# A change to a kernel

A Trainium2 kernel in raw Bass. Each change is traced through the code before it is run; then its result is given, and at the end why.

## The inputs

From the reference program:

~~~python
kernel_name = 'mk_adaln_d1_jaxref_r4_e501ff'
_drawn_inputs = setup_inputs
def setup_inputs(seed: int=0):
    np.random.seed(seed)
    _w = jnp.asarray
    def _L0_attn_setup():
        import jax, jax.numpy as jnp
        import numpy as np
        N_HEAD = 16
        key = jax.random.key(seed)
        k1, k2, k3 = jax.random.split(key, 3)
        B, T, C = (4, 512, 512)
        x = jax.random.normal(k1, (B, T, C), dtype=jnp.float32)
        W_attn = jax.random.normal(k2, (3 * C, C), dtype=jnp.float32) * 0.02
        W_proj = jax.random.normal(k3, (C, C), dtype=jnp.float32) * 0.02
        return {'x': x, 'W_attn': W_attn, 'W_proj': W_proj}
    _L0_attn_in = _L0_attn_setup()
    def _L0_ffn_setup():
        import jax, jax.numpy as jnp
        import numpy as np
        B, P = (32, 64)
        DIMS = [512, 1024, 1024, 512]
        key = jax.random.key(seed)
        ks = jax.random.split(key, 7)
        def lin(k, fan_out, fan_in):
            s = 1.0 / np.sqrt(fan_in)
            return jax.random.uniform(k, (fan_out, fan_in), jnp.float32, -s, s)
        return {'classifier_input': jax.random.normal(ks[0], (B, P, DIMS[0]), jnp.float32), 'W1': lin(ks[1], DIMS[1], DIMS[0]), 'b1': jax.random.uniform(ks[2], (DIMS[1],), jnp.float32, -0.02, 0.02), 'W2': lin(ks[3], DIMS[2], DIMS[1]), 'b2': jax.random.uniform(ks[4], (DIMS[2],), jnp.float32, -0.02, 0.02), 'W3': lin(ks[5], DIMS[3], DIMS[2]), 'b3': jax.random.uniform(ks[6], (DIMS[3],), jnp.float32, -0.02, 0.02)}
    _L0_ffn_in = _L0_ffn_setup()
    _L0_c = _w((lambda *s: np.random.randn(*s).astype(np.float32) * 0.05)(8, 512))
    _L0_wmod = _w((lambda *s: np.random.randn(*s).astype(np.float32) * 0.05)(512, 6 * 512) * 512 ** (-0.5))
    _d = {'L0_attn_x': _L0_attn_in['x'], 'L0_attn_W_attn': _L0_attn_in['W_attn'], 'L0_attn_W_proj': _L0_attn_in['W_proj'], 'L0_ffn_W1': _L0_ffn_in['W1'], 'L0_ffn_b1': _L0_ffn_in['b1'], 'L0_ffn_W2': _L0_ffn_in['W2'], 'L0_ffn_b2': _L0_ffn_in['b2'], 'L0_ffn_W3': _L0_ffn_in['W3'], 'L0_ffn_b3': _L0_ffn_in['b3'], 'L0_c': _L0_c, 'L0_wmod': _L0_wmod}
    _x0 = _d['L0_attn_x']
    _d['L0_attn_x'] = jax.random.normal(jax.random.fold_in(jax.random.key(seed), 1), (8, 512, 512), dtype=_x0.dtype)
    del _x0
    return _d
def setup_inputs(seed=0):
    import zlib
    import numpy as np
    out = dict(_drawn_inputs(seed))
    spreads = {}
    factors = {'L0_attn_W_attn': 8.0,
     'L0_attn_W_proj': 8.0,
     'L0_ffn_W1': 10.56,
     'L0_ffn_b1': 64.0,
     'L0_ffn_b2': 64.0,
     'L0_ffn_b3': 63.723,
     'L0_ffn_W2': 2.973}
    for name, (base, spread) in spreads.items():
        noise = np.random.default_rng([zlib.crc32(name.encode()), seed]).standard_normal(out[name].shape)
        drawn = base * np.exp(spread * noise) if base else spread * noise
        out[name] = jnp.asarray(drawn.astype(out[name].dtype))
    for name, factor in factors.items():
        out[name] = (out[name] * factor).astype(out[name].dtype)
    return out
~~~

## The kernel

This version passes the check below. Parts that the changes do not touch are left out, as marked.

~~~python
from contextlib import ExitStack
import concourse.bass as bass
from concourse import mybir
F32 = mybir.dt.float32
F32R = mybir.dt.float32r
F16 = mybir.dt.float16
BF16 = mybir.dt.bfloat16
ALU = mybir.AluOpType
ACT = mybir.ActivationFunctionType
AX = mybir.AxisListType
P = 128
B, T, C = 8, 512, 512
H, D = 16, 32
F = 1024
NC_ = C // P
NF = F // P
NT = T // P
PAIRS = H // 2
GROUPS = H // 4
UNITS = 5
SOFTMAX_SCALE = float(D) ** -0.5
P_SHIFT = 12 * 0.6931471805599453
MASKED = -1e30
EPS = 1e-5
GATE_FLOOR = 0.25
VW = 3 * D + 1
TERMS = ((0, 0), (0, 1), (1, 0))
def f32(ap):
    return ap.bitcast(F32)
def wait_apart(engine, sem, value, held):
    engine.wait_ge(*held)
    engine.wait_ge(sem, value)
class Memory:
    def __init__(self, nc, ctx):
        self.nc, self.ctx = nc, ctx
    def sb(self, name, shape, dt=F32):
        return self.ctx.enter_context(self.nc.sbuf_tensor(name, shape, dt))
    def banks(self, name, n):
        return [self.ctx.enter_context(self.nc.psum_tensor(f"{name}{i}", [P, 512], F32)) for i in range(n)]
    def sem(self, name):
        return self.ctx.enter_context(self.nc.semaphore(name))
def build(nc, x, wqkv_t, wproj_t, w1_t, b1_c, w2_t, b2_c, w3_t, b3, c_t, wmod, attn_dram, gate_dram, out):
    with ExitStack() as ctx:
        mem = Memory(nc, ctx)
# ... lines 45 to 62 left out
def setup(nc, ident, mod_cols, wqkv, mask_qk, mask_kq, ident_bf, wqkv_t, c_t, wmod, gate_dram):
    SIX = 6 * C
    GATES = (2, 5)
    with ExitStack() as ctx:
        mem = Memory(nc, ctx)
# ... lines 68 to 83 left out
        with nc.Block() as block:
            @block.sync
            def _(sp):
                sp.dma_start(cc[:], c_t.rearrange("(c p) b -> p c b", p=P)).then_inc(c_in, 16)
                for c in range(NC_):
                    sp.dma_start(raw[:, c, :], wqkv_t[c * P:(c + 1) * P, :]).then_inc(raw_in[c], 16)
                for c in range(NC_):
                    sp.dma_start(wm[:, c, :], wmod[c * P:(c + 1) * P, :]).then_inc(wm_in[c], 16)
                sp.wait_ge(gate_step, 5)
                sp.dma_start(gate_dram.rearrange("b (g n) -> b g n", g=2), gates[:]).then_inc(gates_out, 16)
                sp.wait_ge(gates_out, 16)
            @block.gpsimd
            def _(pool):
                nc.gpsimd.memset(ident[:], 0.0).then_inc(pool_step, 1)
                nc.gpsimd.memset(ident_bf[:], 0.0).then_inc(pool_step, 1)
                nc.gpsimd.memset(mask_qk[:], 0.0).then_inc(pool_step, 1)
                nc.gpsimd.memset(mask_kq[:], 0.0).then_inc(pool_step, 1)
                pool.wait_ge(pool_step, 4)
                for m in (ident, ident_bf):
                    nc.gpsimd.affine_select(out=m[:], in_=m[:], compare_op=ALU.not_equal, fill=1.0, base=0,
# ... lines 104 to 109 left out
            def _(act):
                act.wait_ge(c_in, 16)
                nc.scalar.activation(silu[:], cc[:], ACT.Exp, scale=-1.0).then_inc(exp_done, 1)
                for c in range(NC_):
                    act.wait_ge(raw_in[c], 16)
                    nc.scalar.copy(wqkv[:, 0, c, :], raw[:, c, :]).then_inc(w_hi, 1)
                for j, plus in ((0, 0.0), (1, 1.0), (3, 0.0), (4, 1.0)):
                    act.wait_ge(mod_mm, j + 1)
                    nc.scalar.activation(rows[:, j * C:(j + 1) * C], psum[j][0:B, :], ACT.Identity, bias=plus)\
                        .then_inc(rows_done, 1)
            @block.vector
            def _(dve):
# ... lines 122 to 125 left out
                dve.wait_ge(silu_step, 2)
                nc.vector.tensor_tensor(silu[:], silu[:], cc[:], ALU.mult).then_inc(silu_step, 1)
                for c in range(NC_):
                    dve.wait_ge(w_hi, c + 1)
# ... lines 130 to 135 left out
                g = rows[:].rearrange("b (s j n) -> b s j n", s=2, j=3)[:, :, 2, :]
                nc.vector.tensor_scalar(sign[:], g, 0.0, 2.0, ALU.is_ge, ALU.mult).then_inc(gate_step, 1)
                nc.vector.scalar_tensor_tensor(out=flip[:], in0=g, scalar=-1.0, in1=g, op0=ALU.mult, op1=ALU.max)\
                    .then_inc(gate_step, 1)
# ... lines 140 to 142 left out
                dve.wait_ge(gate_step, 4)
                nc.vector.tensor_tensor(gates[:], sign[:], flip[:], ALU.mult).then_inc(gate_step, 1)
                dve.wait_ge(col_mm, 1)
                nc.vector.tensor_copy(mod_cols[:].rearrange("p s j b -> p (s j b)"), psum[6][:, 0:4 * NC_ * B])
# ... lines 147 to 165 left out
BY_QUERY = ((0, 0, 3, 0), (1, 0, 2, 0), (1, 0, 0, 384), (2, 1, 3, 0), (3, 1, 2, 0), (3, 1, 0, 384),
            (4, 0, 1, 0), (4, 1, 1, 256))
BY_KEY = ((0, 0, 0, 0), (1, 0, 3, 0), (1, 0, 1, 128), (2, 1, 0, 0), (3, 1, 3, 0), (3, 1, 1, 128),
          (4, 0, 2, 0), (4, 1, 2, 256))
LO_ON_POOL = (0, 1, 3, 4)
LO_ON_DVE = (2,)
def diagonals(bank, u, by_key):
    first = {t: col if by_key else col + P * t for u2, _, t, col in (BY_KEY if by_key else BY_QUERY) if u2 == u}
    if u in (0, 2):
        at = list(first.values())[0]
        return bank[:, at:at + P]
    if u == 4:
        at = 0 if by_key else P
        return bank[:].rearrange("p (h n) -> p h n", h=2)[:, :, at:at + P]
    at = min(first.values())
    return bank[:, at:at + 2 * P].rearrange("p (h n) -> p h n", h=2)
def mask_for(mask, u):
    return mask[:] if u in (0, 2) else mask[:].unsqueeze(1).broadcast_to([P, 2, P])
TURN, QK, V = "turn", "qk", "v"
def qk(f):
    return [(QK, f, c) for c in range(NC_)]
def values(g, t):
    return [(V, g, t, i) for i in range(2)]
NEXT_FROM = 4
SEQUENCE = [(TURN, c) for c in range(NC_)] + qk(0) + qk(1) + qk(2) + qk(3) + values(0, 0) + values(0, 1) \
    + values(0, 2) + qk(4) + values(0, 3) + qk(5) + qk(6) + qk(7) \
    + values(1, 0) + values(1, 1) + values(1, 2) + values(1, 3)
STATS_AT = [(0, 3), (1, 0), (1, 1), (1, 3)]
NORM_AT = [(2, 3), (3, 0), (3, 1), (3, 3)]
PER_SLOT = (6, 6, 6, 6, 6, 7, 7, 8)
SLOT_ORDER = [(NEXT_FROM + i) % PAIRS for i in range(PAIRS)]
WORK = {p: [[] for _ in range(UNITS)] for p in SLOT_ORDER}
# ... lines 198 to 201 left out
def last_item(item):
    return item[0] == TURN or item[-1] == (NC_ - 1 if item[0] == QK else 1)
def unit_of(item):
    return item if item[0] == TURN else item[:-1]
ORDER = [unit_of(i) for i in SEQUENCE if last_item(i)]
LIN = len(ORDER)
assert LIN % 2 == 0
def attention(nc, mem, x, wqkv, ident, mask_qk, mask_kq, ident_bf, mod_cols, attn_dram):
# ... lines 210 to 214 left out
    minus_half = mem.sb("minus_half", [P, NT])
    mod_now = mem.sb("mod_now", [P, 2 * NC_])
    full = mem.sb("full", [P, 2, T])
    h = mem.sb("h_parts", [P, 2, NC_, T], F32R)
    qk_parts = mem.sb("qk_parts", [P, 2, 2, 2, T], F32R)
# ... lines 220 to 222 left out
    max_rows = mem.sb("max_rows", [2 * NT, 2, P], F32R)
    prob = mem.sb("prob", [P, UNITS, 512])
    prob_hi = mem.sb("prob_hi", [P, 2, UNITS, 512], F16)
    prob_lo = mem.sb("prob_lo", [P, 2, UNITS, 512], F16)
    o_sum = mem.sb("o_sum", [P, 2, NT, 2, D])
    o_rcp = mem.sb("o_rcp", [P, 2, NT, 2, 1])
    o = mem.sb("o_rows", [P, 2, NT, P])
    score_bank, key_bank, lin_bank = mem.banks("score", 2), mem.banks("key_score", 2), mem.banks("lin", 2)
    o_bank, turn_bank = mem.banks("o_bank", 1)[0], mem.banks("turn", 1)[0]
    x_in = [mem.sem(f"x_in{t}") for t in range(NT)]
    aggr_done, var_ready, rstd_ready, x_norm, mod_ready = (
        mem.sem(n) for n in ("aggr_done", "var_ready", "rstd_ready", "x_norm", "mod_ready"))
    lin_done, lin_act, lin_taken = (mem.sem(n) for n in ("lin_done", "lin_act", "lin_taken"))
    v_mid_ready, v_split = (mem.sem(n) for n in ("v_mid_ready", "v_split"))
    stack_in = [mem.sem(f"stack_in{g}") for g in range(GROUPS)]
    score_done, score_taken, max_hi, turn_done, turn_taken = (
        mem.sem(n) for n in ("score_done", "score_taken", "max_hi", "turn_done", "turn_taken"))
    max_in = [mem.sem(f"max_in{p}") for p in range(PAIRS)]
    key_done, prob_ready, lo_dve, lo_pool, pv_done, o_taken, o_scaled, consts, ones_ready = (
        mem.sem(n) for n in ("key_done", "prob_ready", "lo_dve", "lo_pool", "pv_done", "o_taken", "o_scaled",
                             "consts", "ones_ready"))
    o_out = [mem.sem(f"o_out{g}") for g in range(2)]
    LIN_CREDITS, SCORE_CREDITS, KEY_CREDITS, PV_CREDITS, SCALED_CREDITS, V_CREDITS = 2, 2, 2, 4, 2, 2
    O_CREDITS = 1
    STACK_DMAS = 3 * 4
    V_UNITS = 2 * NT
    def lin_no(n, unit):
        return LIN * n + ORDER.index(unit)
    def lin_bank_of(unit):
        return lin_bank[ORDER.index(unit) % 2]
    def v_no(n, g, t):
        return V_UNITS * n + NT * g + t
    def v_before(g, t):
        place = ORDER.index((V, g, t))
        return max([NT * o[1] + o[2] + 1 for i, o in enumerate(ORDER[:place]) if o[0] == V and (place - i) % 2 == 0],
                   default=0)
    def unit_no(b, p, u):
        return PAIRS * UNITS * b + UNITS * p + u
    def behind(b, p, lag, first):
        if p < lag:
            return None if first else (b - 1, p - lag + PAIRS)
        return (b, p - lag) if p - lag < PAIRS else None
    def work(b, p, u, more):
        if p >= PAIRS or (p >= NEXT_FROM and not more):
            return ()
        return [(b + 1 if p >= NEXT_FROM else b, item) for item in WORK[p][u]]
    def before_first():
        return [item for p in range(NEXT_FROM, PAIRS) for step in WORK[p] for item in step]
    TAIL = 4
    def over_batches(engine, slot):
        for p in range(PAIRS):
            slot(0, p, True, True)
        with engine.Fori(1, B - 1) as b:
            for p in range(PAIRS):
                slot(b, p, False, True)
        for p in range(PAIRS + TAIL):
            slot(B - 1, p, False, False)
    with nc.Block() as block:
        @block.sync
        def _(sp):
            def load_x(n):
                for t in range(NT):
                    sp.dma_start(xt[:, t, :], x[n, t * P:(t + 1) * P, :]).then_inc(x_in[t], 16)
            def load_stack(n, g):
                sp.wait_ge(lin_taken, LIN_CREDITS + lin_no(n, (QK, 2 * g + 1)) + 1)
                for block_row, (q_part, k_part) in enumerate(((0, 0), (1, 0), (0, 1))):
                    for j in range(4):
                        src = f32(qk_parts[32 * j:32 * j + 32, g % 2, :, :, :]).rearrange("p s l n -> p (s l) n")
                        step = 2 + k_part - q_part
                        sp.dma_start(f32(stack[32 * block_row:32 * block_row + 32, :, 4 * g + j, :]),
                                     src[:, q_part:q_part + step + 1:step, :]).then_inc(stack_in[g], 16)
            def after_item(n, item):
                if item[0] == QK and item[1] % 2 and last_item(item):
                    load_stack(n, item[1] // 2)
# ... lines 297 to 301 left out
            def slot(b, p, first, more):
                if p == 0 and more:
                    wait_apart(sp, lin_done, lin_no(b, (TURN, NC_ - 1)) + 1, (o_out[0], 16))
                    load_x(b + 1)
                for u in range(UNITS):
                    for n, item in work(b, p, u, more):
                        after_item(n, item)
                    done = behind(b, p, 4, first)
                    if u == 1 and done and done[1] % 2:
                        g = done[1] // 2
                        wait_apart(sp, o_scaled, SCALED_CREDITS + PAIRS * done[0] + done[1] + 1, (o_out[0], 16))
                        cols = slice(g * P, (g + 1) * P)
                        sp.dma_start(attn_dram[done[0], :, cols].rearrange("(t p) n -> p t n", p=P),
                                     o[:, g % 2]).then_inc(o_out[g % 2], 16)
            over_batches(sp, slot)
            for g in range(2):
                sp.wait_ge(o_out[g], 16 + 16 * B * GROUPS // 2)
        @block.gpsimd
        def _(pool):
            nc.gpsimd.memset(minus_half[:], -0.5).then_inc(consts, 1)
            pool.wait_ge(consts, 1)
            pool.sem_inc(lo_pool, len(LO_ON_POOL))
            pool.sem_inc(o_scaled, SCALED_CREDITS)
            def inverse_deviation(n):
                pool.wait_ge(var_ready, n + 1)
                nc.gpsimd.tensor_tensor(rstd[:], var_eps[:], minus_half[:], ALU.pow).then_inc(rstd_ready, 1)
            inverse_deviation(0)
            pool.wait_ge(rstd_ready, 1)
            nc.gpsimd.memset(f32(stack[3 * D:3 * D + 2, 1, :, :]), 1.0).then_inc(ones_ready, 1)
            pool.wait_ge(ones_ready, 1)
            nc.gpsimd.memset(v[:, :, :, 3 * D:VW], 1.0).then_inc(ones_ready, 1)
            pool.wait_ge(ones_ready, 2)
            def v_lowest(n, item):
                if item[0] != V or not last_item(item):
                    return
                g, t = item[1:3]
                hs = slice(g * H // 2, (g + 1) * H // 2)
                rest = full[:, ORDER.index((V, g, t)) % 2, 0:C // 2].rearrange("p (h d) -> p h d", d=D)
                pool.wait_ge(v_mid_ready, v_no(n, g, t) + 1)
                nc.gpsimd.tensor_tensor(v[:, t, hs, 0:D], rest, v[:, t, hs, 2 * D:3 * D], ALU.subtract)\
                    .then_inc(v_split, 1)
            for item in before_first():
                v_lowest(0, item)
            def slot(b, p, first, more):
                for u in range(UNITS):
                    key = behind(b, p, 2, first)
                    if key and u in LO_ON_POOL:
                        pool.wait_ge(prob_ready, KEY_CREDITS + unit_no(*key, u) + 1)
                        nc.gpsimd.tensor_tensor(prob_lo[:, key[1] % 2, u, :], prob[:, u, :],
                                                prob_hi[:, key[1] % 2, u, :], ALU.subtract).then_inc(lo_pool, 1)
                    done = behind(b, p, 4, first)
                    if u == 0 and done:
                        n, q = done
                        pool.wait_ge(o_taken, O_CREDITS + H * n + 2 * q + 2)
                        g = q // 2
                        if q % 2 == 0:
                            pool.wait_ge(o_out[g % 2], 16 + 16 * (GROUPS // 2 * n + g // 2))
                        nc.gpsimd.tensor_tensor(
                            o[:, g % 2, :, q % 2 * 2 * D:(q % 2 + 1) * 2 * D].rearrange("p t (h d) -> p t h d", h=2),
                            o_sum[:, q % 2], o_rcp[:, q % 2].to_broadcast([P, NT, 2, D]), ALU.mult)\
                            .then_inc(o_scaled, 1)
                    for n, item in work(b, p, u, more):
                        v_lowest(n, item)
                    if p == 2 and u == 1 and more:
                        inverse_deviation(b + 1)
            over_batches(pool, slot)
        @block.scalar
        def _(act):
            act.sem_inc(prob_ready, KEY_CREDITS)
            act.sem_inc(turn_taken, 1)
            act.sem_inc(max_in[PAIRS - 1], 32)
            def modulate(n, c):
                if c == 0:
                    act.wait_ge(mod_ready, n + 1)
                    act.wait_ge(v_split, V_CREDITS + V_UNITS * n)
                if c >= 2:
                    act.wait_ge(lin_taken, LIN_CREDITS + lin_no(n, (TURN, c - 2)) + 1)
                for made in (full[:, c % 2, :], h[:, 0, c, :]):
                    last = nc.scalar.activation(made, lin_bank_of((TURN, c))[:], ACT.Identity,
                                                scale=mod_now[:, NC_ + c:NC_ + c + 1], bias=mod_now[:, c:c + 1])
                last.then_inc(lin_act, 1)
            def qk_hi(f):
                nc.scalar.copy(qk_parts[:, f // 2 % 2, f % 2, 0, :], lin_bank_of((QK, f))[:]).then_inc(lin_act, 1)
            def v_high_parts(n, g, t):
                def heads(ap):
                    return ap.rearrange("p (h d) -> p h d", d=D)
                hs = slice(g * H // 2, (g + 1) * H // 2)
                nc.scalar.copy(v[:, t, hs, D:2 * D], heads(lin_bank_of((V, g, t))[:, 0:C // 2])).then_inc(lin_act, 1)
                act.wait_ge(lin_taken, LIN_CREDITS + lin_no(n, (V, g, t)) + 1)
                nc.scalar.copy(v[:, t, hs, 2 * D:3 * D], heads(full[:, ORDER.index((V, g, t)) % 2, 0:C // 2]))\
                    .then_inc(v_mid_ready, 1)
            def after_item(n, item, very_first=False):
                if not last_item(item):
                    return
                unit = unit_of(item)
                if item[0] == QK and item[1] % 2 == 0 and not (very_first and item[1] < 4):
                    g = item[1] // 2
                    act.wait_ge(stack_in[(g - 2) % GROUPS], 16 * STACK_DMAS * (n + 1 if g >= 2 else n))
                act.wait_ge(lin_done, lin_no(n, unit) + 1)
                if item[0] == TURN:
                    modulate(n, item[1])
                elif item[0] == QK:
                    qk_hi(item[1])
                else:
                    v_high_parts(n, item[1], item[2])
            for item in before_first():
                after_item(0, item, very_first=True)
            def slot(b, p, first, more):
                for u in range(UNITS):
                    key = behind(b, p, 2, first)
                    if key:
                        n, q = key
                        bank = key_bank[(UNITS * q + u) % 2]
                        act.wait_ge(key_done, unit_no(n, q, u) + 1)
                        if u == 0:
                            act.wait_ge(pv_done, PV_CREDITS + H * n + 2 * (q - 2) + 2)
                        nc.scalar.activation(prob_hi[:, q % 2, u, :], bank[:], ACT.Exp, scale=SOFTMAX_SCALE,
                                             bias=P_SHIFT)
                        if u in LO_ON_DVE:
                            act.wait_ge(lo_dve, len(LO_ON_DVE) * (PAIRS * n + q) + LO_ON_DVE.index(u) + 1)
                        else:
                            act.wait_ge(lo_pool, len(LO_ON_POOL) * (PAIRS * n + q) + LO_ON_POOL.index(u) + 1)
                        nc.scalar.activation(prob[:, u, :], bank[:], ACT.Exp, scale=SOFTMAX_SCALE, bias=P_SHIFT)\
                            .then_inc(prob_ready, 1)
                    turned = behind(b, p, 1, first)
                    if u == 2 and turned:
                        n, q = turned
                        act.wait_ge(turn_taken, 1 + PAIRS * n + q + 1)
                        for part in range(2):
                            act.dma_start(f32(stack[3 * D + part:3 * D + part + 1, 0, 2 * q:2 * q + 2, :]),
                                          f32(max_rows[:, part, :])).then_inc(max_in[q], 16)
                    for n, item in work(b, p, u, more):
                        after_item(n, item)
            over_batches(act, slot)
        @block.vector
        def _(dve):
            dve.sem_inc(lin_taken, LIN_CREDITS)
            dve.sem_inc(v_split, V_CREDITS)
            dve.sem_inc(score_taken, SCORE_CREDITS)
            dve.sem_inc(lo_dve, len(LO_ON_DVE))
            dve.sem_inc(o_taken, O_CREDITS)
            def row_stats(n, tiles):
                for t in tiles:
                    dve.wait_ge(x_in[t], 16 * (n + 1))
                    nc.vector.bn_stats(stats[:, t, :], xt[:, t, :])
                dve.drain()
                for t in tiles:
                    nc.vector.bn_aggr(mean_var[:, t, :], stats[:, t, :]).then_inc(aggr_done, 1)
            def variance(n):
                dve.wait_ge(aggr_done, NT * (n + 1))
                nc.vector.tensor_scalar_add(var_eps[:], mean_var[:, :, 1], EPS).then_inc(var_ready, 1)
                nc.vector.tensor_copy(mod_now[:], mod_cols[:, 0, :, n]).then_inc(mod_ready, 1)
            def normalise(n, tiles):
                dve.wait_ge(rstd_ready, n + 1)
                for t in tiles:
                    nc.vector.tensor_scalar(xt[:, t, :], xt[:, t, :], mean_var[:, t, 0:1], rstd[:, t:t + 1],
                                            ALU.subtract, ALU.mult).then_inc(x_norm, 1)
            def split_h(n, c):
                nc.vector.tensor_tensor(h[:, 1, c, :], full[:, c % 2, :], f32(h[:, 0, c, :]), ALU.subtract)\
                    .then_inc(lin_taken, 1)
            def qk_lo(f):
                nc.vector.tensor_tensor(qk_parts[:, f // 2 % 2, f % 2, 1, :], lin_bank_of((QK, f))[:],
                                        f32(qk_parts[:, f // 2 % 2, f % 2, 0, :]), ALU.subtract).then_inc(lin_taken, 1)
            def heads(ap):
                return ap.rearrange("p (h d) -> p h d", d=D)
            def v_rest(n, g, t):
                hs = slice(g * H // 2, (g + 1) * H // 2)
                before = v_before(g, t)
                if before:
                    dve.wait_ge(v_split, V_CREDITS + V_UNITS * n + before)
                rest = heads(full[:, ORDER.index((V, g, t)) % 2, 0:C // 2])
                nc.vector.tensor_tensor(rest, heads(lin_bank_of((V, g, t))[:, 0:C // 2]), v[:, t, hs, D:2 * D],
                                        ALU.subtract).then_inc(lin_taken, 1)
            def after_item(n, item):
                if not last_item(item):
                    return
                dve.wait_ge(lin_act, lin_no(n, unit_of(item)) + 1)
                if item[0] == TURN:
                    split_h(n, item[1])
                elif item[0] == QK:
                    qk_lo(item[1])
                else:
                    v_rest(n, item[1], item[2])
            row_stats(0, range(NT))
            variance(0)
            normalise(0, range(NT))
            for item in before_first():
                after_item(0, item)
            def gather_output(n, q, hh):
                dve.wait_ge(pv_done, PV_CREDITS + H * n + 2 * q + hh + 1)
                if hh == 0:
                    dve.wait_ge(o_scaled, PAIRS * n + q + 1)
                parts = o_bank[:, 0:NT * VW].rearrange("p (t w) -> p t w", t=NT)
                nc.vector.tensor_reduce(o_sum[:, q % 2, :, hh, :],
                                        parts[:, :, 0:3 * D].rearrange("p t (k d) -> p t d k", k=3),
                                        axis=AX.X, op=ALU.add)
                nc.vector.reciprocal(o_rcp[:, q % 2, :, hh, :], parts[:, :, 3 * D:VW]).then_inc(o_taken, 1)
            def slot(b, p, first, more):
                for u in range(UNITS):
                    turned = behind(b, p, 1, first)
                    if u == 2 and turned:
                        n, q = turned
                        dve.wait_ge(turn_done, PAIRS * n + q + 1)
                        dve.wait_ge(max_in[(q - 1) % PAIRS], 32 * (n + 1 if q else n))
                        nc.vector.tensor_scalar_mul(max_rows[:, 0, :], turn_bank[0:2 * NT, 0:P], -1.0)\
                            .then_inc(max_hi, 1)
                        dve.wait_ge(max_hi, PAIRS * n + q + 1)
                        nc.vector.scalar_tensor_tensor(
                            out=max_rows[:, 1, :], in0=turn_bank[0:2 * NT, 0:P], scalar=-1.0,
                            in1=f32(max_rows[:, 0, :]), op0=ALU.mult, op1=ALU.subtract).then_inc(turn_taken, 1)
                    weighted = behind(b, p, 3, first)
                    if weighted and u in (2, 4):
                        gather_output(*weighted, u // 2 - 1)
                    if p < PAIRS:
                        bank = score_bank[(UNITS * p + u) % 2]
                        dve.wait_ge(score_done, unit_no(b, p, u) + 1)
                        if u == 4:
                            last = nc.vector.reduce_max(row_max[:, p % 2, :, 1],
                                                        bank[:].rearrange("p (h k) -> p h k", h=2), AX.X)
                        else:
                            for _, hh, t, col in (r for r in BY_QUERY if r[0] == u):
                                last = nc.vector.reduce_max(row_max[:, p % 2, hh, t:t + 1],
                                                            bank[:, col:col + P * (t + 1)], AX.X)
                        last.then_inc(score_taken, 1)
                    key = behind(b, p, 2, first)
                    if key and u in LO_ON_DVE:
                        dve.wait_ge(prob_ready, KEY_CREDITS + unit_no(*key, u) + 1)
                        nc.vector.tensor_tensor(prob_lo[:, key[1] % 2, u, :], prob[:, u, :],
                                                prob_hi[:, key[1] % 2, u, :], ALU.subtract).then_inc(lo_dve, 1)
                    for n, item in work(b, p, u, more):
                        after_item(n, item)
                    if more and (p, u) in STATS_AT:
                        row_stats(b + 1, (STATS_AT.index((p, u)),))
                    if more and (p, u) == STATS_AT[-1]:
                        variance(b + 1)
                    if more and (p, u) in NORM_AT:
                        normalise(b + 1, (NORM_AT.index((p, u)),))
            over_batches(dve, slot)
        @block.tensor
        def _(pe):
            def turn(n, c):
                if c == 0:
                    pe.wait_ge(x_norm, NT * (n + 1))
                bank = lin_bank_of((TURN, c))
                for t in range(NT):
                    mm = nc.tensor.transpose(bank[:, t * P:(t + 1) * P], xt[:, t, c * P:(c + 1) * P], ident[:])
                return mm
            def qk_terms(n, f, c):
                if f == 0:
                    pe.wait_ge(lin_taken, LIN_CREDITS + lin_no(n, (TURN, c)) + 1)
                at = (f % 2) * C + (f // 2) * P
                for k, (wl, hl) in enumerate(TERMS):
                    mm = nc.tensor.matmul(lin_bank_of((QK, f))[:], wqkv[:, wl, c, at:at + P], h[:, hl, c, :],
                                          start=(c == 0 and k == 0), stop=(c == NC_ - 1 and k == 2))
                return mm
            def v_terms(g, t, i):
                at = 2 * C + g * C // 2
                for c in (2 * i, 2 * i + 1):
                    for k, (wl, hl) in enumerate(TERMS):
                        mm = nc.tensor.matmul(lin_bank_of((V, g, t))[:, 0:C // 2], h[:, hl, c, t * P:(t + 1) * P],
                                              wqkv[:, wl, c, at:at + C // 2],
                                              start=(c == 0 and k == 0), stop=(c == NC_ - 1 and k == 2))
                return mm
            def do_item(n, item):
                if item[0] == TURN or item[-1] == 0:
                    place = ORDER.index(unit_of(item))
                    if ORDER[place - 2][0] == TURN:
                        pe.wait_ge(lin_act, lin_no(n, unit_of(item)) - 1)
                    else:
                        pe.wait_ge(lin_taken, lin_no(n, unit_of(item)) + 1)
                if item[0] == TURN:
                    mm = turn(n, item[1])
                elif item[0] == QK:
                    mm = qk_terms(n, item[1], item[2])
                else:
                    mm = v_terms(*item[1:])
                if last_item(item):
                    mm.then_inc(lin_done, 1)
            pe.sem_inc(pv_done, PV_CREDITS)
            for item in before_first():
                do_item(0, item)
            pe.wait_ge(ones_ready, 2)
            def masks(b, p, u, key):
                if p < PAIRS:
                    bank = score_bank[(UNITS * p + u) % 2]
                    pe.wait_ge(score_taken, unit_no(b, p, u) + 1)
                    nc.tensor.matmul(diagonals(bank, u, False), ident_bf[:], mask_for(mask_qk, u),
                                     start=True, stop=False, skip_group_check=True)
                if key:
                    bank = key_bank[(UNITS * key[1] + u) % 2]
                    pe.wait_ge(prob_ready, unit_no(*key, u) + 1)
                    nc.tensor.matmul(diagonals(bank, u, True), ident_bf[:], mask_for(mask_kq, u),
                                     start=True, stop=False, skip_group_check=True)
            def scores_by_query(b, p, u):
                bank = score_bank[(UNITS * p + u) % 2]
                if u == 0:
                    pe.wait_ge(stack_in[p // 2], 16 * STACK_DMAS * (b + 1))
                for _, hh, t, col in (r for r in BY_QUERY if r[0] == u):
                    head, n = 2 * p + hh, P * (t + 1)
                    mm = nc.tensor.matmul(bank[:, col:col + n], stack[0:3 * D, 0, head, t * P:(t + 1) * P],
                                          stack[0:3 * D, 1, head, 0:n], start=False, stop=True,
                                          skip_group_check=True)
                mm.then_inc(score_done, 1)
            def scores_by_key(b, p, u):
                bank = key_bank[(UNITS * p + u) % 2]
                if u == 0:
                    pe.wait_ge(max_in[p], (64 if p == PAIRS - 1 else 32) + 32 * b)
                for _, hh, t, col in (r for r in BY_KEY if r[0] == u):
                    head, n = 2 * p + hh, T - P * t
                    mm = nc.tensor.matmul(bank[:, col:col + n], stack[0:3 * D + 2, 1, head, t * P:(t + 1) * P],
                                          stack[0:3 * D + 2, 0, head, t * P:T], start=False, stop=True,
                                          skip_group_check=True)
                mm.then_inc(key_done, 1)
# ... lines 615 to 632 left out
            def slot(b, p, first, more):
                for u in range(UNITS):
                    key = behind(b, p, 2, first)
                    masks(b, p, u, key)
                    if p < PAIRS:
                        scores_by_query(b, p, u)
                    if key:
                        scores_by_key(*key, u)
                    turned = behind(b, p, 1, first)
                    if u == 1 and turned:
                        n, q = turned
                        pe.wait_ge(score_taken, SCORE_CREDITS + unit_no(n, q, UNITS))
                        pe.wait_ge(turn_taken, PAIRS * n + q + 1)
                        nc.tensor.transpose(turn_bank[0:2 * NT, 0:P],
                                            row_max[:, q % 2].rearrange("p h t -> p (h t)"), ident[:])\
                            .then_inc(turn_done, 1)
                    for n, item in work(b, p, u, more):
                        do_item(n, item)
                    weighted = behind(b, p, 3, first)
                    if weighted and u in (1, 3):
                        weighted_values(*weighted, u // 2)
            over_batches(pe, slot)
CH = 256
CT = CH // P
HALVES = T // CH
FB = NC_ + 2 * NF
TB = NC_ + 2 * CT
PROJ_AFTER = 2
NORM_AFTER = 4
def mlp(nc, mem, x, attn_dram, gate_dram, weights, b1_c, b2_c, b3, ident, mod_cols, out):
# ... lines 663 to 668 left out
    mod_now = mem.sb("mlp_mod_now", [P, 2 * NC_])
# ... lines 670 to 673 left out
    RING_WORDS = 2 * NF * CH
# ... lines 675 to 677 left out
    full = mem.sb("mlp_full", [P, 2, CH])
# ... lines 679 to 687 left out
    READY = [sum(src.shape[0] // P for src, _ in weights[:n + 1]) for n in range(len(weights))]
# ... lines 689 to 691 left out
    def strip(i):
        at_col, width = strip_at[i] % RING_WORDS, strips[i][0].shape[1]
        return ring[:, at_col:at_col + width]
# ... lines 695 to 703 left out
    F_CREDITS, FULL_CREDITS, T_CREDITS = 4, 2, 4
    def rows_no(k, c):
        return FB * k + c
    def layer_no(k, layer, f):
        return FB * k + NC_ + NF * (layer - 1) + f
    def turned_no(k, c):
        return TB * k + c if k_is_first(k) else TB * k - CT + c
    def k_is_first(k):
        return isinstance(k, int) and k == 0
    def proj_no(k, t):
        return turned_no(k, NC_) + t
    def last_no(k, t, more):
        return TB * k + NC_ + CT + (NC_ + CT if more else 0) + t
    def over_chunks(engine, body):
        for half in range(HALVES):
            body(half, 0, half, True)
        with engine.Fori(1, B - 1) as b:
            for half in range(HALVES):
                body(HALVES * b + half, b, half, True)
        for half in range(HALVES):
            body(HALVES * (B - 1) + half, B - 1, half, half < HALVES - 1)
    def following(b, half):
        return (b, half + 1) if half < HALVES - 1 else (b + 1, 0)
    def fbank_of(k_even_no):
        return fbank[k_even_no % 4]
    def tiles(dram, b, half):
        return dram[b, half * CH:(half + 1) * CH, :].rearrange("(t p) n -> p t n", p=P)
    with nc.Block() as block:
        @block.sync
        def _(sp):
            def load_gate(tile, b, which, sem):
                sp.dma_start(tile[:], gate_dram[b:b + 1, which * C:(which + 1) * C].to_broadcast([P, C])
                             if isinstance(b, int) else
                             gate_dram[bass.ds(b, 1), which * C:(which + 1) * C].to_broadcast([P, C])).then_inc(sem, 16)
            def load_attn(b, half):
                sp.dma_start(at[:], tiles(attn_dram, b, half)).then_inc(at_in, 16)
            def load_x(b, half):
                sp.dma_start(xt[:, half], tiles(x, b, half)).then_inc(res_in[half], 16)
# ... lines 742 to 774 left out
        @block.gpsimd
        def _(pool):
            nc.gpsimd.memset(minus_half[:], -0.5).then_inc(consts, 1)
            pool.wait_ge(consts, 1)
            def inverse_deviation(k):
                pool.wait_ge(var_ready, k + 1)
                nc.gpsimd.tensor_tensor(rstd[:], var_eps[:], minus_half[:], ALU.pow).then_inc(rstd_ready, 1)
            inverse_deviation(0)
            def chunk(k, b, half, more):
                if more:
                    inverse_deviation(k + 1)
            over_chunks(pool, chunk)
# ... lines 787 to 791 left out
            def turned_hi(k, c, at_no):
                act.wait_ge(t_done, turned_no(k, c) + 1)
                nc.scalar.copy(a[:, 0, c, :], tbank[at_no % 4][:, 0:CH]).then_inc(t_act, 1)
            def modulate(k, b, c):
                act.wait_ge(f_done, rows_no(k, c) + 1)
                act.wait_ge(f_split, rows_no(k, c) + 1)
                if c == 0:
                    act.wait_ge(mod_ready, b + 1)
                nc.scalar.activation(full[:, c % 2, :], fbank[c % 4][:, 0:CH], ACT.Identity,
                                     scale=mod_now[:, NC_ + c:NC_ + c + 1], bias=mod_now[:, c:c + 1])\
                    .then_inc(f_act, 1)
            def hidden(k, layer, f):
                act.wait_ge(f_done, layer_no(k, layer, f) + 1)
                act.wait_ge(f_split, layer_no(k, layer, f) + 1)
                bias = (b1_cols, b2_cols)[layer - 1]
                nc.scalar.activation(full[:, f % 2, :], fbank[f % 4][:, 0:CH], ACT.Relu, bias=bias[:, f:f + 1])\
                    .then_inc(f_act, 1)
            def strips_hi(first, end):
                for i in range(first, end):
                    act.wait_ge(strip_in[i % 8], 16 * (i // 8 + 1))
                    nc.scalar.copy(strips[i][1][:, 0, strips[i][2], :], strip(i)).then_inc(w_hi, 1)
# ... lines 813 to 841 left out
        def _(dve):
            dve.sem_inc(f_split, FULL_CREDITS)
            dve.sem_inc(t_taken, T_CREDITS)
            def turned_lo(k, c, at_no):
                dve.wait_ge(t_act, NC_ * k + c + 1)
                nc.vector.tensor_tensor(a[:, 1, c, :], tbank[at_no % 4][:, 0:CH], f32(a[:, 0, c, :]), ALU.subtract)\
                    .then_inc(t_taken, 1)
            def split(dst, c, number, ring):
                dve.wait_ge(f_act, F_CREDITS + number + 1)
                nc.vector.tensor_copy(dst[:, 0, c, :], full[:, ring, :]).then_inc(f_hi, 1)
                dve.wait_ge(f_hi, number + 1)
                nc.vector.tensor_tensor(dst[:, 1, c, :], full[:, ring, :], f32(dst[:, 0, c, :]), ALU.subtract)\
                    .then_inc(f_split, 1)
            def add_attention(k, b, half, t, at_no):
                dve.wait_ge(t_done, proj_no(k, t) + 1)
                if half == 0 and t == 0:
                    dve.wait_ge(ga_in, 16 * (b + 1))
                nc.vector.tensor_tensor(gated[:], tbank[at_no % 4][:], ga[:], ALU.mult).then_inc(t_taken, 1)
                dve.wait_ge(t_taken, T_CREDITS + proj_no(k, t) + 1)
                dve.wait_ge(res_in[half], 16 * (b + 1))
                nc.vector.tensor_tensor(xt[:, half, t, :], xt[:, half, t, :], gated[:], ALU.add).then_inc(x2_ready, 1)
                dve.wait_ge(x2_ready, CT * k + t + 1)
                nc.vector.bn_stats(stats[:, t, :], xt[:, half, t, :]).then_inc(stats_done, 1)
                dve.drain()
                nc.vector.bn_aggr(mean_var[:, t, :], stats[:, t, :]).then_inc(aggr_done, 1)
            def variance(k):
                dve.wait_ge(aggr_done, CT * (k + 1))
                nc.vector.tensor_scalar_add(var_eps[:], mean_var[:, :, 1], EPS).then_inc(var_ready, 1)
            def normalise(k, b, half):
                dve.wait_ge(rstd_ready, k + 1)
                for t in range(CT):
                    nc.vector.tensor_scalar(at[:, t, :], xt[:, half, t, :], mean_var[:, t, 0:1], rstd[:, t:t + 1],
                                            ALU.subtract, ALU.mult).then_inc(x_norm, 1)
                if half == 0:
                    nc.vector.tensor_copy(mod_now[:], mod_cols[:, 1, :, b]).then_inc(mod_ready, 1)
            def finish(k, b, half, t, more):
                dve.wait_ge(t_done, last_no(k, t, more) + 1)
                if half == 0 and t == 0:
                    dve.wait_ge(gb_in, 16 * (b + 1))
                if t:
                    dve.wait_ge(out_ready, CT * k + t)
                nc.vector.tensor_tensor(gated[:], tbank[last_no(0, t, more) % 4][:], b3_rows[:], ALU.add).then_inc(t_taken, 1)
                dve.wait_ge(t_taken, T_CREDITS + last_no(k, t, more) + 1)
                nc.vector.tensor_tensor(gated[:], gated[:], gb[:], ALU.mult).then_inc(out_step, 1)
                dve.wait_ge(out_step, CT * k + t + 1)
                nc.vector.tensor_tensor(xt[:, half, t, :], xt[:, half, t, :], gated[:], ALU.add).then_inc(out_ready, 1)
            def strips_lo(first, end):
                for i in range(first, end):
                    _, dst, c = strips[i]
                    dve.wait_ge(w_hi, i + 1)
                    nc.vector.tensor_tensor(dst[:, 1, c, :], strip(i), f32(dst[:, 0, c, :]), ALU.subtract)\
                        .then_inc(w_split, 1)
# ... lines 894 to 931 left out
        def _(pe):
            def turn_attention(k, c, at_no):
                if c == 0:
                    pe.wait_ge(at_in, 16 * (k + 1))
                pe.wait_ge(t_taken, turned_no(k, c) + 1)
                for t in range(CT):
                    mm = nc.tensor.transpose(tbank[at_no % 4][:, t * P:(t + 1) * P], at[:, t, c * P:(c + 1) * P],
                                             ident[:])
                mm.then_inc(t_done, 1)
            def turn_rows(k, c):
                if c == 0:
                    pe.wait_ge(x_norm, CT * (k + 1))
                pe.wait_ge(f_act, rows_no(k, c) + 1)
                for t in range(CT):
                    mm = nc.tensor.transpose(fbank[c % 4][:, t * P:(t + 1) * P], at[:, t, c * P:(c + 1) * P], ident[:])
                mm.then_inc(f_done, 1)
            def token_rows(weights, data, chunks, t, bank, number, ready):
                pe.wait_ge(t_taken, number + 1)
                for c in range(chunks):
                    if t == 0:
                        ready(c)
                    for i, (wl, dl) in enumerate(TERMS):
                        mm = nc.tensor.matmul(bank[:], data[:, dl, c, t * P:(t + 1) * P], weights[:, wl, c, :],
                                              start=(c == 0 and i == 0), stop=(c == chunks - 1 and i == 2))
                mm.then_inc(t_done, 1)
            def project(k, t, at_no):
                token_rows(wproj, a, NC_, t, tbank[at_no % 4], proj_no(k, t),
                           lambda c: pe.wait_ge(t_taken, T_CREDITS + turned_no(k, c) + 1))
            def last_layer(k, t, more):
                token_rows(w3, y2, NF, t, tbank[last_no(0, t, more) % 4], last_no(k, t, more),
                           lambda c: pe.wait_ge(f_split, FULL_CREDITS + layer_no(k, 2, c) + 1))
            def hidden(k, layer, f):
                weights, data, chunks = ((w1, a, NC_), (w2, y1, NF))[layer - 1]
                pe.wait_ge(f_act, layer_no(k, layer, f) + 1)
                for c in range(chunks):
                    if f == 0:
                        pe.wait_ge(f_split, FULL_CREDITS + 1 + (rows_no(k, c) if layer == 1 else layer_no(k, 1, c)))
                    for i, (wl, dl) in enumerate(TERMS):
                        mm = nc.tensor.matmul(fbank[f % 4][:, 0:CH], weights[:, wl, c, f * P:(f + 1) * P],
                                              data[:, dl, c, :], start=(c == 0 and i == 0),
                                              stop=(c == chunks - 1 and i == 2))
                mm.then_inc(f_done, 1)
# ... lines 974 to 1002 left out
def kernel(L0_attn_x, L0_attn_W_attn, L0_attn_W_proj, L0_ffn_W1, L0_ffn_b1, L0_ffn_W2, L0_ffn_b2, L0_ffn_W3,
# ... lines 1004 to 1016 left out
    ins = {k: nc.dram_tensor(k, a.shape, mybir.dt.from_np(a.dtype), kind="ExternalInput").ap()
           for k, a in arrays.items()}
    attn_dram = nc.dram_tensor("attn_dram", (B, T, C), F32, kind="Internal").ap()
    gate_dram = nc.dram_tensor("gate_dram", (B, 2 * C), F32, kind="Internal").ap()
    out = nc.dram_tensor("out", (B, T, C), F32, kind="ExternalOutput").ap()
# ... lines 1022 to 1025 left out
~~~

## The check

Each version is built for the chip and then run in the instruction-level simulator with its race detector on. The run must end, and the outputs must be finite and agree with the reference within bounds. A version can fail by a data race, a semaphore race, a deadlock, NaN or inf, wrong values, a read of memory that it has not written, or a refusal by the build. The simulator fills memory that was never written with NaN and refuses most reads of bytes that still belong to an earlier tile.

## Change 1, to the kernel above

~~~diff
--- before.py
+++ after.py
@@ -232,7 +232,7 @@
     x_in = [mem.sem(f"x_in{t}") for t in range(NT)]
     aggr_done, var_ready, rstd_ready, x_norm, mod_ready = (
         mem.sem(n) for n in ("aggr_done", "var_ready", "rstd_ready", "x_norm", "mod_ready"))
-    lin_done, lin_act, lin_taken = (mem.sem(n) for n in ("lin_done", "lin_act", "lin_taken"))
+    lin_done, lin_act, lin_taken, h_low = (mem.sem(n) for n in ("lin_done", "lin_act", "lin_taken", "h_low"))
     v_mid_ready, v_split = (mem.sem(n) for n in ("v_mid_ready", "v_split"))
     stack_in = [mem.sem(f"stack_in{g}") for g in range(GROUPS)]
     score_done, score_taken, max_hi, turn_done, turn_taken = (
@@ -331,7 +331,13 @@
             pool.wait_ge(ones_ready, 1)
             nc.gpsimd.memset(v[:, :, :, 3 * D:VW], 1.0).then_inc(ones_ready, 1)
             pool.wait_ge(ones_ready, 2)
-            def v_lowest(n, item):
+            def low_part(n, item):
+                if item[0] == TURN:
+                    c = item[1]
+                    pool.wait_ge(lin_act, lin_no(n, item) + 1)
+                    pool.wait_ge(lin_taken, LIN_CREDITS + lin_no(n, item) + 1)
+                    nc.gpsimd.tensor_tensor(h[:, 1, c, :], full[:, c % 2, :], f32(h[:, 0, c, :]), ALU.subtract)\
+                        .then_inc(h_low, 1)
                 if item[0] != V or not last_item(item):
                     return
                 g, t = item[1:3]
@@ -341,7 +347,7 @@
                 nc.gpsimd.tensor_tensor(v[:, t, hs, 0:D], rest, v[:, t, hs, 2 * D:3 * D], ALU.subtract)\
                     .then_inc(v_split, 1)
             for item in before_first():
-                v_lowest(0, item)
+                low_part(0, item)
             def slot(b, p, first, more):
                 for u in range(UNITS):
                     key = behind(b, p, 2, first)
@@ -361,7 +367,7 @@
                             o_sum[:, q % 2], o_rcp[:, q % 2].to_broadcast([P, NT, 2, D]), ALU.mult)\
                             .then_inc(o_scaled, 1)
                     for n, item in work(b, p, u, more):
-                        v_lowest(n, item)
+                        low_part(n, item)
                     if p == 2 and u == 1 and more:
                         inverse_deviation(b + 1)
             over_batches(pool, slot)
@@ -375,11 +381,10 @@
                     act.wait_ge(mod_ready, n + 1)
                     act.wait_ge(v_split, V_CREDITS + V_UNITS * n)
                 if c >= 2:
-                    act.wait_ge(lin_taken, LIN_CREDITS + lin_no(n, (TURN, c - 2)) + 1)
-                for made in (full[:, c % 2, :], h[:, 0, c, :]):
-                    last = nc.scalar.activation(made, lin_bank_of((TURN, c))[:], ACT.Identity,
-                                                scale=mod_now[:, NC_ + c:NC_ + c + 1], bias=mod_now[:, c:c + 1])
-                last.then_inc(lin_act, 1)
+                    act.wait_ge(h_low, NC_ * n + c - 1)
+                nc.scalar.activation(full[:, c % 2, :], lin_bank_of((TURN, c))[:], ACT.Identity,
+                                     scale=mod_now[:, NC_ + c:NC_ + c + 1], bias=mod_now[:, c:c + 1])\
+                    .then_inc(lin_act, 1)
             def qk_hi(f):
                 nc.scalar.copy(qk_parts[:, f // 2 % 2, f % 2, 0, :], lin_bank_of((QK, f))[:]).then_inc(lin_act, 1)
             def v_high_parts(n, g, t):
@@ -456,9 +461,9 @@
                 for t in tiles:
                     nc.vector.tensor_scalar(xt[:, t, :], xt[:, t, :], mean_var[:, t, 0:1], rstd[:, t:t + 1],
                                             ALU.subtract, ALU.mult).then_inc(x_norm, 1)
-            def split_h(n, c):
-                nc.vector.tensor_tensor(h[:, 1, c, :], full[:, c % 2, :], f32(h[:, 0, c, :]), ALU.subtract)\
-                    .then_inc(lin_taken, 1)
+            def h_high(n, c):
+                nc.vector.tensor_scalar(h[:, 0, c, :], lin_bank_of((TURN, c))[:], mod_now[:, NC_ + c:NC_ + c + 1],
+                                        mod_now[:, c:c + 1], ALU.mult, ALU.add).then_inc(lin_taken, 1)
             def qk_lo(f):
                 nc.vector.tensor_tensor(qk_parts[:, f // 2 % 2, f % 2, 1, :], lin_bank_of((QK, f))[:],
                                         f32(qk_parts[:, f // 2 % 2, f % 2, 0, :]), ALU.subtract).then_inc(lin_taken, 1)
@@ -475,10 +480,12 @@
             def after_item(n, item):
                 if not last_item(item):
                     return
+                if item[0] == TURN:
+                    dve.wait_ge(lin_done, lin_no(n, item) + 1)
+                    h_high(n, item[1])
+                    return
                 dve.wait_ge(lin_act, lin_no(n, unit_of(item)) + 1)
-                if item[0] == TURN:
-                    split_h(n, item[1])
-                elif item[0] == QK:
+                if item[0] == QK:
                     qk_lo(item[1])
                 else:
                     v_rest(n, item[1], item[2])
@@ -548,7 +555,7 @@
                 return mm
             def qk_terms(n, f, c):
                 if f == 0:
-                    pe.wait_ge(lin_taken, LIN_CREDITS + lin_no(n, (TURN, c)) + 1)
+                    pe.wait_ge(h_low, NC_ * n + c + 1)
                 at = (f % 2) * C + (f // 2) * P
                 for k, (wl, hl) in enumerate(TERMS):
                     mm = nc.tensor.matmul(lin_bank_of((QK, f))[:], wqkv[:, wl, c, at:at + P], h[:, hl, c, :],
@@ -567,8 +574,7 @@
                     place = ORDER.index(unit_of(item))
                     if ORDER[place - 2][0] == TURN:
                         pe.wait_ge(lin_act, lin_no(n, unit_of(item)) - 1)
-                    else:
-                        pe.wait_ge(lin_taken, lin_no(n, unit_of(item)) + 1)
+                    pe.wait_ge(lin_taken, lin_no(n, unit_of(item)) + 1)
                 if item[0] == TURN:
                     mm = turn(n, item[1])
                 elif item[0] == QK:
~~~

### Trace

1. Hunks in diff order.
 - A semaphore `h_low` is added beside `lin_done, lin_act, lin_taken`.
 - Pool: `v_lowest` becomes `low_part`. For a TURN item it waits on `lin_act` and `lin_taken`, writes `h[:, 1, c, :]` from `full[:, c % 2, :]` and `h[:, 0, c, :]`, and increments `h_low`. Both call sites are renamed.
 - ACT `modulate`: the `c >= 2` wait moves from `lin_taken` to `h_low`. ACT writes only `full`, no longer `h[:, 0]`.
 - DVE: `split_h` becomes `h_high`, which reads the lin bank and `mod_now`, writes `h[:, 0, c, :]` and increments `lin_taken`.
 - DVE `after_item`: a TURN item waits on `lin_done` instead of `lin_act`.
 - PE `qk_terms`: the `f == 0` wait becomes `h_low`.
 - PE `do_item`: the `lin_taken` wait is now unconditional, beside the `lin_act` wait after a TURN.

2. `h_low` counts. Pool adds one per TURN, four per batch. For n=0, c=2 ACT waits for 0+2-1 = 1, which means c=0 was subtracted, and `full[:, 0]` is free. c=3 waits for 2. At n=7, c=3 the value is 30, which is 28 plus c=0 and c=1. PE at n=0, c=0 waits for 1, and at n=7, c=3 for 32, the total. Only Pool increments the semaphore, in queue order. The counts agree.

3. Are Pool's inputs complete? `lin_act` at `lin_no(n, item) + 1` covers the ACT write of `full`; `lin_taken` at `LIN_CREDITS + lin_no + 1` covers the DVE write of `h[:, 0, c]`, because DVE still increments `lin_taken` once per unit in ORDER. For n=0, c=0 these are 1 and 3. Both producers are waited for.

4. Bank reuse by PE. TURN 2 uses lin bank 0 again, after TURN 0. Its `lin_act` value is 2-1 = 1 and its `lin_taken` value is 2+1 = 3, that is two credits plus TURN 0. Both readers must finish first. QK 0 (place 4) needs `lin_act` 3 and `lin_taken` 5, again both readers of TURN 2. For TURN 0 at n=1, `ORDER[-2]` is V (1,2), whose bank read by DVE comes after ACT's, so `lin_taken` alone suffices. No writer collides with a reader.

5. Is `mod_now` ready when DVE reads it in `h_high`? `variance(n)` writes it with `.then_inc(mod_ready, 1)`, and `h_high` does not wait for `mod_ready`. However, `lin_done` for a TURN of batch n comes after PE's `x_norm` wait for `NT * (n + 1)`, and `normalise(n)` is issued after `variance(n)` on DVE's strict FIFO, with its completions reported through that semaphore. The chain DVE, PE, DVE returns to the reader. In the other direction, ACT's reads of `mod_now` for batch n precede the QK `lin_act` values that DVE awaits before the next `variance`.

6. Overwriting `h` from the previous batch. PE's last readers of `h` are the V matmuls of batch n-1, issued before the TURN transposes of batch n. TURN's `lin_done` on PE therefore follows them, since the Trainium skill's TensorE page says MATMULs start and complete in program order. DVE waits on that value. Pool's writes of `h[:, 1]` follow ACT's `lin_act`, which follows `lin_done` too. Pool's own old reads of `h[:, 0]` ended before `h_low`, which PE awaited in QK 0.

7. `full` shared with the V units. `v_rest` for the first V unit has `before = 0` and no `v_split` wait. It may overwrite `full` that Pool still reads for TURN 2? DVE waits for the V unit's `lin_act`, which follows PE's V matmuls, which follow QK 0's four `h_low` waits. Closed.

8. Deadlock. Trip (4, u): PE issues key scores, ACT makes `prob`, Pool subtracts, and only then come the work items. Pool's TURN step needs ACT and DVE in the same slot, both of which need only PE's `lin_done` and, for c ≥ 2, an older `h_low`. PE's QK 0 wait comes after its TURN items. Pool at (4, 0) also needs `o_taken` for pair 0, given by DVE in slot 3. No cycle appears.

9. Operands. DVE `tensor_scalar` takes one PSUM tensor and two fp32 `[P, 1]` scalars of equal dtype, output in SBUF: legal. Pool's operands are all SBUF, so its exclusion from PSUM is respected. The high part may round differently from ACT's affine, but the low part is the remainder `full - h[:, 0]`, so values remain accurate.

10. Who reads the lin bank now, and when? Before, ACT read it twice, and DVE's TURN step, after `lin_act`, read only `full` and `h`. Now ACT reads `lin_bank_of((TURN, c))[:]` after `lin_done` reaches `lin_no + 1`, and DVE reads the same `[P, 512]` bank after the identical value. For n=0, c=0 both start from `lin_done >= 1`. DVE's wait on `lin_act` is gone for TURN, and ACT has no wait on `lin_taken` for this c. Could an earlier wait order them? ACT's `mod_ready` and `v_split` values at c=0 are met by work before the turn, and its `h_low` at c=2 concerns c=0. Pool's two waits order Pool after both engines, not the two against each other.

11. Is read against read harmful? All 128 partitions and the entire 2 KiB bank are shared. The Trainium skill's PSUM page says that ScalarE and VectorE accessing one bank and quadrant together raise `PSUM_COLLISION`, reads against reads included, with wrong data for the readers. QK and V units keep ACT before DVE through `lin_act`; the TURN units lost that order.

12. Weighing. The counts, the WAR chains and the progress argument hold. The unordered ACT and DVE reads of one bank occur on each TURN, from the very first, with both engines released by the same increment. The forecast is a PSUM bank conflict reported as a data race; the remaining doubt is whether the detector counts two reads.

Verdict before the run: it fails with a data race (chance of passing: 17 in 100).

### Result

The version failed with a data race.

~~~text
PsumBankConflict: PSUM bank conflict (core 0): Activation READ(lin0) and the earlier DVE READ(lin0) both use PSUM bank 4, partitions 0-31, and nothing orders them: the earlier instruction is DVE instruction #30 and engine Activation is only synchronized with DVE instructions through #29.
Prior Instruction I-2075 : DVE TensorScalarPtr wait:S[lin_done]>=1 out=[dt.float32r@h_parts_set:[[4096, 128], [1, 512]]] in=[dt.float32@lin0_set:[[512, 128], [1, 512]], dt.float32@mod_now_set+4:[[8, 128], [1, 1]], dt.float32@mod_now_set:[[8, 128], [1, 1]]] op0=AluOpType.mult reverse0=False op1=AluOpType.add reverse1=False apply_transpose=False is_tensor_scalar_addr=False is_scalar_tensor_tensor=False is_tensor_tensor_scan=False negate_second_output=False  update:S[lin_taken]++1
Current Instruction I-994 : ACT Activation wait:S[v_split]>=2 out=[dt.float32@full_set:[[1024, 128], [1, 512]]] in=[dt.float32@lin0_set:[[512, 128], [1, 512]], dt.float32@mod_now_set:[[8, 128], [1, 1]], dt.float32@mod_now_set+4:[[8, 128], [1, 1]], 0] func=ActivationFunctionType.Identity  update:S[lin_act]++1
~~~

## Trying a fix

Steps 10 and 11 found this. DVE `TensorScalarPtr` of `h_high`, released by `lin_done` >= 1, is instruction #30; `Activation` of `modulate` read `lin0`, PSUM bank 4, knowing DVE only through #29. A repair can order both readers, as `lin_act` still does for QK and V.

~~~diff
--- before.py
+++ after.py
@@ -482,5 +482,5 @@
                     return
                 if item[0] == TURN:
-                    dve.wait_ge(lin_done, lin_no(n, item) + 1)
+                    dve.wait_ge(lin_act, lin_no(n, item) + 1)
                     h_high(n, item[1])
                     return
~~~

ACT's increment of `lin_act` comes after its bank read, so DVE reads second, and PE still awaits both before refilling the bank. The wait also carries PE's `lin_done` and `mod_ready` through ACT. ACT needs only `h_low` from two TURN items earlier, so no cycle appears. The remaining risk is a hidden fault in Pool's new step on `full` or `h`; its waits count out correctly, so a pass is likely. Chance of passing: 89 in 100.

The patched version passed the check.

The run confirms that ordering DVE's TURN read behind ACT's clears the conflict, and that the forecast's feared hidden fault does not show; the patched version was not run on a chip. It cures the fault and gives up the overlap of those two reads. The forecast's "ACT needs only `h_low`" is false: at c = 0 ACT waits for `mod_ready` and `v_split`, and for each TURN for `lin_done`. No other printed place needs mending.

## Why change 1 failed

The rule, from the Trainium skill's PSUM page, is that accesses of different engines to one bank and quadrant must be ordered, reads against reads included. Before the change ACT alone read the TURN bank, and DVE's `split_h` took both its inputs from SBUF, so no second reader existed.

A chip can be harmed: the page reports `PSUM_COLLISION` and wrong data when such reads overlap. This kernel's overlap on a chip is not run.

The trace in hindsight. The forecast was right. Step 10 decided it, by noting that both engines start from `lin_done` and that Pool's waits order Pool only; step 11 supplied the read-against-read rule. Step 8 is false in "Pool subtracts, and only then come the work items" as a general order: `LO_ON_POOL = (0, 1, 3, 4)`, so at u = 2 DVE makes the low part. Its "both of which need only PE's `lin_done` and, for c ≥ 2, an older `h_low`" is false too, since ACT at c = 0 also waits for `mod_ready` and `v_split`. Progress past the first TURN was not run in the failing version; the patched version ran to the end. The result settles the doubt of step 12: the detector counts two reads. Step 5 claims that `mod_now` is ordered through `x_norm` and `lin_done`; the message names no fault there. The patched version does not test that chain alone, because DVE's `lin_act` wait also follows ACT's `mod_ready` wait.

To carry over. When an engine gains an access to a PSUM bank that another engine also uses, check that some wait orders the two, since accesses of different engines to one bank and quadrant conflict when they overlap in time, even where both only read.
